# A change to a kernel

A Trainium2 kernel in raw Bass. Each change is traced through the code before it is run; then its result is given, and at the end why.

## The inputs

The reference program's inputs, by name, type and shape:

~~~text
x: float32 [4, 256, 256]
ctx_1024: float32 [4, 256, 128]
g_xattn: float32 [1]
g_ffn: float32 [1]
L0_xattn_in_proj_w: float32 [256, 128]
L0_xattn_conv_w: float32 [256, 1, 4]
L0_xattn_conv_b: float32 [256]
L0_xattn_x_proj_w: float32 [40, 256]
L0_xattn_dt_proj_w: float32 [256, 8]
L0_xattn_dt_proj_b: float32 [256]
L0_xattn_A_log: float32 [256, 16]
L0_xattn_D: float32 [256]
L0_ffn_w13: float32 [1408, 256]
L0_ffn_w2: float32 [256, 704]
L0_ffn_norm_w: float32 [704]
~~~

## The kernel

This version passes the check below. Parts that the changes do not touch are left out, as marked.

~~~python
import concourse.bass as bass
from concourse import mybir
from contextlib import ExitStack
fp32 = mybir.dt.float32
bf16 = mybir.dt.bfloat16
ALU = mybir.AluOpType
ACT = mybir.ActivationFunctionType
AX = mybir.AxisListType
P = 128
BATCH, L, DI = 4, 256, 256
DM = 128
NS, RANK, TAPS = 16, 8, 4
HALVES = DI // P
GN = 4
NG = NS // GN
HID = 704
HPAD = 768
FB = HPAD // P
UC = HID // 2
EPS = 1e-5
MAGIC = 1.5 * 2.0 ** 23
SMALL = 2.0 ** -8
CLAMP = 2.0 ** 60
BANK = 512
NWORK = 3
WARM = (8, 10)
NWP = 9
GT = 4
TICKS = GT * NG
CORE = [
# ... lines 31 to 34 left out
def tiles(b, i):
    return range(i, i + 1) if b == BATCH - 1 else range(HALVES)
def group(b, i):
    if b == BATCH - 1:
        return P * (i // 2), P, 2 * GN * (i % 2), 2 * GN
    return 0, L, GN * i, GN
def chain(b):
# ... lines 42 to 78 left out
    for i in range(HALVES):
        steps += [("iqT", i, "pe", 37.5 + i), ("iqT", i, "act", 38 + i), ("down", i, "pe", 39 + 0.5 * i),
                  ("final", i, "dve", 40 + 0.5 * i)]
    return steps
ONCE = [("warm", 0, "pe", -30), ("winT", 0, "pe", -29), ("winT", 0, "act", -28), ("xpwT", 0, "pe", -14.8),
        ("xpwT", 0, "act", -14.5), ("dtwT", 0, "pe", -14.4), ("dtwT", 0, "dve", -14), ("nega", 0, "act", -14.2),
        ("warm", 1, "pe", -13.5), ("diag", 0, "pool", -3)]
ONCE += [("sel", 0, "act", -16), ("xstat", 0, "dve", 1), ("xrs", 0, "act", 2), ("gates", 0, "dve", 3)]
for _i in range(NWP):
    ONCE += [("w", _i, "pe", _i - 12), ("w_hi", _i, "act", _i - 11), ("w_res", _i, "dve", _i - 10),
             ("w_mid", _i, "act", _i - 9), ("w_lo", _i, "pool", _i - 8)]
FILLS = {
    "winT": [("winT", "act")], "xpwT": [("xpwT", "act")], "dtwT": [("dtwT", "dve")], "w": [("w_res", "dve")],
    "ctxT": [("ctxT", "act")], "inproj": [("conv", "dve")], "xdbl": [("split", "dve")], "dtproj": [("absx", "act")],
    "yT": [("x1", "dve")], "xqT": [("xqT", "act")], "up": [("relu", "act"), ("gate", "dve")],
    "iqT": [("iqT", "act"), ("iqT", "act")], "down": [("final", "dve")],
}
def schedule():
    timed = [(t, name, e, 0, i) for name, i, e, t in ONCE]
    for b in range(BATCH):
        for name, i, e, t in chain(b):
            timed.append((TICKS * b + t, name, e, b, i))
        for g in range(NG):
            for name, e, t in CORE:
                timed.append((TICKS * b + GT * g + t, name, e, b, g))
    timed.sort(key=lambda s: s[0])
    return {e: [(name, b, i) for _, name, en, b, i in timed if en == e] for e in ("pe", "act", "dve", "pool")}
ORDER = schedule()
def number_banks():
    number = {}
    for name, b, i in ORDER["pe"]:
        for n in range(len(FILLS.get(name, []))):
            number[(name, b, i, n)] = len(number)
    by = [None] * len(number)
    for e in ("act", "dve"):
        count = 0
# ... lines 115 to 121 left out
WORK_AT, WORK_BY = number_banks()
def build(nc, a, out):
    ctx = ExitStack()
    with ctx:
        def sb(name, shape, dt=fp32):
            return ctx.enter_context(nc.sbuf_tensor(name, shape, dt))
        def sem(name):
            return ctx.enter_context(nc.semaphore(name))
# ... lines 130 to 147 left out
        normw = sb("normw", [P, HID])
# ... lines 149 to 164 left out
        du = sb("du", [P, 2, HALVES, L])
# ... lines 166 to 171 left out
        hb = sb("hb", [P, 3, HALVES, GN * L])
        cs = sb("cs", [P, 2, GN * L])
        edge = sb("edge", [P, HALVES, NS])
        carry = sb("carry", [P, HALVES, NS])
# ... lines 176 to 185 left out
        ru = sb("ru", [P, 2, HALVES, HPAD])
        gg = sb("gg", [P, 2, HALVES, HID])
        gw = sb("gw", [P, 2, HALVES, HID])
        ssq = sb("ssq", [P, BATCH, HALVES])
# ... lines 190 to 192 left out
        gam = sb("gam", [P, BATCH, HALVES])
        gc = sb("gc", [P, BATCH, HALVES])
        gos = sb("gos", [P, BATCH, HALVES])
        iqT = sb("iqT", [P, 2, HALVES, FB, P], bf16)
# ... lines 197 to 202 left out
        b_ps = ctx.enter_context(nc.psum_tensor("b_ps", [P, 2, BANK], fp32))
        c_ps = ctx.enter_context(nc.psum_tensor("c_ps", [P, 2, BANK], fp32))
        y_ps = ctx.enter_context(nc.psum_tensor("y_ps", [P, HALVES, L], fp32))
        w_ps = ctx.enter_context(nc.psum_tensor("w_ps", [P, NWORK, BANK], fp32))
        l_ctx0, l_ctx, l_win, l_conv, l_xpw, l_dtw, l_dtb, l_alog, l_x, l_w13, l_w2, l_nw, l_g, l_d = (
            sem(n) for n in ("l_ctx0", "l_ctx", "l_win", "l_conv", "l_xpw", "l_dtw", "l_dtb", "l_alog", "l_x",
                             "l_w13", "l_w2", "l_nw", "l_g", "l_d"))
# ... lines 210 to 212 left out
        pool_c = sem("pool_c")
        sel_ok = sem("sel_ok")
        work_full = sem("work_full")
        free = {"act": sem("work_free_act"), "dve": sem("work_free_dve")}
        winT_ok, dtwT_ok, nega_ok, gexp_ok = (sem(n) for n in ("winT_ok", "dtwT_ok", "nega_ok", "gexp_ok"))
        gates_ok, xmv_ok, xrs_ok = (sem(n) for n in ("gates_ok", "xmv_ok", "xrs_ok"))
        ctxT_ok, conv_e, clamp_ok, sig_ok, u_ok = (
            sem(n) for n in ("ctxT_ok", "conv_e", "clamp_ok", "sig_ok", "u_ok"))
        dtlow_ok, bcs_ok, abs_ok, q_ok, ql_ok, lw_ok, lns_ok, dt_ok, du_ok = (
            sem(n) for n in ("dtlow_ok", "bcs_ok", "abs_ok", "q_ok", "ql_ok", "lw_ok", "lns_ok", "dt_ok", "du_ok"))
        rr_ok, cubic_ok, soft_ok = (sem(n) for n in ("rr_ok", "cubic_ok", "soft_ok"))
        zn_ok, ze_ok, sz_ok = (sem(n) for n in ("zn_ok", "ze_ok", "sz_ok"))
        b_full, b_free, c_full, cs_ok = (sem(n) for n in ("b_full", "b_free", "c_full", "cs_ok"))
        dA_zero, dA_ok, scan_ok, hc_ok, red_ok = (sem(n) for n in ("dA_zero", "dA_ok", "scan_ok", "hc_ok", "red_ok"))
        edge_x, edge_ok, carry_ok, cut_ok = (sem(n) for n in ("edge_x", "edge_ok", "carry_ok", "cut_ok"))
        diag_ok, yz_ok = (sem(n) for n in ("diag_ok", "yz_ok"))
        fmv_ok, frs_ok, finv_ok, xqm_ok, xqT_ok = (
            sem(n) for n in ("fmv_ok", "frs_ok", "finv_ok", "xqm_ok", "xqT_ok"))
        gg_ok, gw_ok, ssq_ok = (sem(n) for n in ("gg_ok", "gw_ok", "ssq_ok"))
        gv_ok, grs_ok, iq_ok = (
            sem(n) for n in ("gv_ok", "grs_ok", "iq_ok"))
        stored = [sem("stored0"), sem("stored1")]
        whi_ok, wmid_ok, wlo_ok = (sem(n) for n in ("whi_ok", "wmid_ok", "wlo_ok"))
        block = ctx.enter_context(nc.Block())
        def bank(name, b, i, n=0):
            return w_ps[:, WORK_AT[(name, b, i, n)] % NWORK, :]
        def full(name, b, i, n=0):
            return WORK_AT[(name, b, i, n)] + 1
        def emptied(name, b, i, n=0):
            return WORK_BY[WORK_AT[(name, b, i, n)]][1]
        def tokens(b, i):
            return slice(P * tiles(b, i)[0], P * (tiles(b, i)[-1] + 1))
        def summed(b, i):
            return NG // 2 * (i + 1) if b == BATCH - 1 else NG
        def states(buf, b, i):
            return buf.rearrange("p (n l) -> p n l", l=group(b, i)[1])
        def wp_cols(i):
            if i < 6:
                kh, c0 = i // 3, (i % 3) * BANK
                n = min(BANK, 2 * HID - c0)
                return n, [w13T[:, s, kh, c0:c0 + n] for s in range(3)]
            c0 = (i - 6) * BANK
            return BANK, [w2T[:, s, c0:c0 + BANK] for s in range(3)]
        def products(eng, E, name, b, i):
            p = b % 2
            if name == "u":
                eng.wait_ge(sig_ok, b + 1)
                if b >= 2:
                    eng.wait_ge(yz_ok, b - 1)
                E.tensor_tensor(u[:, p], xc[:, :], sg[:, :], ALU.mult).then_inc(u_ok, 1)
            elif name == "cubic":
                eng.wait_ge(rr_ok, b + 1)
                E.tensor_tensor(rr[:, :], rr[:, :], q[:, :], ALU.mult).then_inc(cubic_ok, 1)
            elif name == "dtadd":
                eng.wait_ge(soft_ok, b + 1)
                eng.wait_ge(free["act"], emptied("dtproj", b, i))
                E.tensor_tensor(dt[:, p], xs[:, :], lw[:, :], ALU.add).then_inc(dt_ok, 1)
            elif name == "du":
                eng.wait_ge(dt_ok, b + 1)
                E.tensor_tensor(du[:, p], dt[:, p], u[:, p], ALU.mult).then_inc(du_ok, 1)
            elif name == "gated":
                eng.wait_ge(free["dve"], emptied("up", b, 2 * i + 1, 1))
                E.tensor_tensor(gg[:, p, i], gg[:, p, i], ru[:, p, i, 0:HID], ALU.mult).then_inc(gg_ok, 1)
                eng.wait_ge(gg_ok, HALVES * b + i + 1)
                if b + i == 0:
                    eng.wait_ge(l_nw, 16)
                E.tensor_tensor(gw[:, p, i], gg[:, p, i], normw[:, :], ALU.mult).then_inc(gw_ok, 1)
        @block.sync
        def _(sp):
            ctx_v = a["ctx_1024"].rearrange("b (h p) d -> p (b h) d", p=P)
            x_v = a["x"].rearrange("b (h p) l -> p b h l", p=P)
            xp = a["L0_xattn_x_proj_w"]
            def small(t, n):
                with nc.allow_non_contiguous_dma("one column of channels per half"):
                    return sp.dma_start(t[:, :], a["L0_xattn_" + n].rearrange("(h p) -> p h", p=P))
            sp.dma_start(ctx_in[:, 0:HALVES, :], ctx_v[:, 0:HALVES, :]).then_inc(l_ctx0, 16)
            sp.dma_start(win_in[:, :, :], a["L0_xattn_in_proj_w"].rearrange("(h p) d -> p h d", p=P)).then_inc(l_win, 16)
            sp.dma_start(convw[:, :, :], a["L0_xattn_conv_w"].rearrange("(h p) o k -> p h (o k)", p=P)).then_inc(l_conv, 16)
            small(convb, "conv_b").then_inc(l_conv, 16)
            sp.wait_ge(pool_k, 3)
            sp.dma_start(xpw_in[0:RANK, :], xp[0:RANK, :]).then_inc(l_xpw, 16)
            for r in range(1, 4):
                sp.dma_start(xpw_in[32 * r:32 * r + 2 * NS, :], xp[RANK:RANK + 2 * NS, :]).then_inc(l_xpw, 16)
            sp.dma_start(dtw_in[:, :, :], a["L0_xattn_dt_proj_w"].rearrange("(h p) r -> p h r", p=P)).then_inc(l_dtw, 16)
            small(dtb, "dt_proj_b").then_inc(l_dtb, 16)
            sp.dma_start(nega[:, :, :], a["L0_xattn_A_log"].rearrange("(h p) n -> p h n", p=P)).then_inc(l_alog, 16)
            sp.dma_start(w13_in[:, :, :], a["L0_ffn_w13"].rearrange("(t p) d -> p t d", p=P)).then_inc(l_w13, 16)
            sp.dma_start(w2_in[:, :, 0:HID], a["L0_ffn_w2"].rearrange("(h p) f -> p h f", p=P)).then_inc(l_w2, 16)
            sp.dma_start(ctx_in[:, HALVES:, :], ctx_v[:, HALVES:, :]).then_inc(l_ctx, 16)
            sp.dma_start(x[:, :], x_v).then_inc(l_x, 16)
            for i, n in enumerate(("g_xattn", "g_ffn")):
                sp.dma_start(gtmp[:, i:i + 1], a[n].unsqueeze(0).broadcast_to([P, 1])).then_inc(l_g, 16)
            small(dskip, "D").then_inc(l_d, 16)
            sp.dma_start(normw[:, :], a["L0_ffn_norm_w"].unsqueeze(0).broadcast_to([P, HID])).then_inc(l_nw, 16)
            out_v = out.rearrange("b (h p) d -> b h p d", p=P)
            for t in range(BATCH * HALVES):
                sp.wait_ge(free["dve"], emptied("down", t // HALVES, t % HALVES))
                sp.dma_start(out_v[t // HALVES, t % HALVES], fin[:, t % 2, :]).then_inc(stored[t % 2], 16)
            for t in range(2):
                sp.wait_ge(stored[t], 16 * BATCH * HALVES // 2)
        @block.gpsimd
        def _(pool):
            n = [0]
            def link(ins):
                n[0] += 1
                ins.then_inc(pool_c, 1)
                pool.wait_ge(pool_c, n[0])
            nc.gpsimd.memset(identf[:, :], 0.0).then_inc(pool_k, 1)
            nc.gpsimd.memset(pick[:, :], 0.0).then_inc(pool_k, 1)
            nc.gpsimd.memset(xpw_in[:, :], 0.0).then_inc(pool_k, 1)
            nc.gpsimd.memset(lnsmall[:, :], SMALL)
            pool.wait_ge(pool_k, 3)
            nc.gpsimd.affine_select(out=identf[:, :], in_=identf[:, :], compare_op=ALU.not_equal, fill=1.0, base=0,
                                    pattern=[[-1, P]], channel_multiplier=1).then_inc(pool_k, 1)
            for r in range(1, 4):
                link(nc.gpsimd.affine_select(out=pick[:, :], in_=pick[:, :], compare_op=ALU.not_equal, fill=1.0,
                                             base=-32 * r, pattern=[[-1, 2 * NS]], channel_multiplier=1))
            nc.gpsimd.memset(w2_in[:, :, HID:HPAD], 0.0).then_inc(pool_k, 1)
            nc.gpsimd.memset(dA[:, :, :, :, 0:1], 0.0).then_inc(dA_zero, 1)
            for name, b, i in ORDER["pool"]:
                p = b % 2
                k = b * NG + i
                if name in ("u", "cubic", "dtadd", "du", "gated"):
                    products(pool, nc.gpsimd, name, b, i)
                elif name == "sz":
                    pool.wait_ge(ze_ok, b + 1)
                    nc.gpsimd.tensor_tensor(ze[:, p], zn[:, :], ze[:, p], ALU.mult).then_inc(sz_ok, 1)
                elif name in ("out0", "out1"):
                    h = int(name[-1])
                    if h == 0:
                        pool.wait_ge(cs_ok, 2 * (k + 1))
                    pool.wait_ge(scan_ok, HALVES * k + h + 1)
                    if b == BATCH - 1 and i < 2:
                        s0, sn = group(b, i)[2:]
                        if i == 0 and h == 0:
                            pool.wait_ge(edge_ok, 1)
                        nc.gpsimd.tensor_tensor(carry[:, h, s0:s0 + sn], states(hb[:, k % 3, h], b, i)[:, :, P - 1],
                                                edge[:, h, s0:s0 + sn], ALU.mult).then_inc(carry_ok, 1)
                        pool.wait_ge(carry_ok, HALVES * i + h + 1)
                    nc.gpsimd.tensor_tensor(hb[:, k % 3, h], hb[:, k % 3, h], cs[:, k % 2], ALU.mult).then_inc(hc_ok, 1)
                elif name == "diag":
                    pool.wait_ge(l_d, 16)
                    for h in range(HALVES):
                        nc.gpsimd.tensor_scalar(diag[:, h], identf[:, :], dskip[:, h:h + 1], None,
                                                ALU.mult).then_inc(diag_ok, 1)
                elif name == "w_lo":
                    n_, parts = wp_cols(i)
                    pool.wait_ge(wmid_ok, i + 1)
                    nc.gpsimd.tensor_tensor(parts[2], wres[:, i % 3, 0:n_], parts[1], ALU.subtract).then_inc(wlo_ok, 1)
        @block.scalar
        def _(act):
            n = [0]
            act_fn = nc.scalar.activation
            def link(ins):
                n[0] += 1
                ins.then_inc(act_k, 1)
                act.wait_ge(act_k, n[0])
# ... lines 370 to 372 left out
            for name, b, i in ORDER["act"]:
                p = b % 2
                k = b * NG + i
                if name == "winT":
                    act.wait_ge(work_full, full("winT", 0, 0))
                    act_fn(winT[:, :], bank("winT", 0, 0)[:, 0:DI], ACT.Copy).then_inc(free["act"], 1)
                elif name == "xpwT":
                    act.wait_ge(work_full, full("xpwT", 0, 0))
                    act_fn(xpwT[:, :, :].rearrange("p h m -> p (h m)"), bank("xpwT", 0, 0)[:, 0:DI],
                           ACT.Copy).then_inc(free["act"], 1)
                elif name == "nega":
                    act.wait_ge(l_alog, 16)
# ... lines 385 to 388 left out
                elif name == "ctxT":
                    act.wait_ge(work_full, full("ctxT", b, i))
                    act_fn(ctxT[:, p], bank("ctxT", b, i)[:, 0:L], ACT.Copy).then_inc(free["act"], 1)
                elif name == "sigm0":
                    act.wait_ge(free["dve"], emptied("inproj", b, i))
                    act_fn(sg[:, :], xc[:, :], ACT.Exp, scale=-1.0).then_inc(conv_e, 1)
                elif name == "sigm1":
# ... lines 396 to 398 left out
                elif name == "absx":
# ... lines 400 to 406 left out
                    for h in range(HALVES):
                        last = act_fn(xs[:, h], d_ps[:, h], ACT.Relu, bias=dtb[:, h:h + 1])
                    last.then_inc(free["act"], 1)
                    act.wait_ge(abs_ok, b + 1)
                    act_fn(q[:, :], q[:, :], ACT.Exp, scale=-1.0).then_inc(q_ok, 1)
# ... lines 412 to 427 left out
                elif name in ("decay0", "decay1"):
# ... lines 429 to 432 left out
                    if k >= 2:
                        act.wait_ge(scan_ok, HALVES * (k - 2) + h + 1)
                    l0, ln, s0, sn = group(b, i)
                    dA_g = states(dA[:, k % 2, h].rearrange("p n l -> p (n l)"), b, i)
                    if b == BATCH - 1 and i < 2:
                        act_fn(dA_g[:, :, 0], pick[:, 0:sn], ACT.Copy, scale=0.0).then_inc(cut_ok, 1)
                    for s in range(sn):
                        last = act_fn(dA_g[:, s, 1:ln], dt[:, p, h, l0 + 1:l0 + ln], ACT.Exp,
                                      scale=nega[:, h, s0 + s:s0 + s + 1])
                    last.then_inc(dA_ok, 1)
                elif name == "edge":
                    act.wait_ge(edge_x, HALVES)
                    act_fn(edge[:, :, :], edge[:, :, :], ACT.Exp).then_inc(edge_ok, 1)
                elif name == "c_copy":
                    if k >= 2:
                        act.wait_ge(hc_ok, HALVES * (k - 1))
                    for c in range(2):
                        act.wait_ge(c_full, 2 * k + c + 1)
                        act_fn(cs[:, k % 2, c * BANK:(c + 1) * BANK], c_ps[:, c, :], ACT.Copy).then_inc(cs_ok, 1)
                elif name == "rs1":
                    act.wait_ge(fmv_ok, b + i + 1)
                    ts = slice(tiles(b, i)[0], tiles(b, i)[-1] + 1)
                    link(act_fn(frs[:, b, ts], fs[:, b, ts], ACT.Ln))
                    act_fn(fsd[:, b, ts], frs[:, b, ts], ACT.Exp, scale=0.5)
                    act_fn(frs[:, b, ts], frs[:, b, ts], ACT.Exp, scale=-0.5).then_inc(frs_ok, 1)
                elif name == "xqT":
                    act.wait_ge(work_full, full("xqT", b, i))
                    ts = slice(tiles(b, i)[0], tiles(b, i)[-1] + 1)
                    x_ps = bank("xqT", b, i).rearrange("p (k h t) -> p k h t", k=HALVES, h=HALVES)
                    act_fn(xqT[:, :, ts, :], x_ps[:, :, ts, :], ACT.Copy, bias=-MAGIC).then_inc(free["act"], 1)
                elif name == "relu":
                    h, c = i // 2, i % 2
                    act.wait_ge(work_full, full("up", b, i, 0))
                    act.wait_ge(finv_ok, b + 1 + (h if b == BATCH - 1 else 0))
                    act_fn(ru[:, p, h, c * UC:(c + 1) * UC], bank("up", b, i, 0)[:, 0:UC], ACT.Relu,
                           scale=finv[:, b, h:h + 1]).then_inc(free["act"], 1)
                elif name == "square":
                    act.wait_ge(gg_ok, HALVES * b + i + 1)
                    act_fn(ru[:, p, i, 0:HID], gg[:, p, i], ACT.Square, accum_out=ssq[:, b, i:i + 1]).then_inc(ssq_ok, 1)
                elif name == "rs2":
                    act.wait_ge(gv_ok, b + 1 + i)
                    hs = slice(i, i + 1) if b == BATCH - 1 else slice(0, HALVES)
                    link(act_fn(grs[:, b, hs], gv[:, b, hs], ACT.Ln))
                    act_fn(gsd[:, b, hs], grs[:, b, hs], ACT.Exp, scale=0.5)
                    act_fn(grs[:, b, hs], grs[:, b, hs], ACT.Exp, scale=-0.5).then_inc(grs_ok, 1)
                elif name == "iqT":
                    for c in range(2):
                        act.wait_ge(work_full, full("iqT", b, i, c))
                        act_fn(iqT[:, p, i, 3 * c:3 * c + 3, :].rearrange("p f t -> p (f t)"),
                               bank("iqT", b, i, c)[:, 0:3 * P], ACT.Copy, bias=-MAGIC).then_inc(free["act"], 1)
                elif name == "w_hi":
                    n_, parts = wp_cols(i)
                    act.wait_ge(work_full, full("w", 0, i))
                    act_fn(parts[0], bank("w", 0, i)[:, 0:n_], ACT.Copy).then_inc(whi_ok, 1)
                elif name == "w_mid":
                    n_, parts = wp_cols(i)
                    act.wait_ge(free["dve"], emptied("w", 0, i))
                    act_fn(parts[1], wres[:, i % 3, 0:n_], ACT.Copy).then_inc(wmid_ok, 1)
        @block.vector
        def _(dve):
            V = nc.vector
            n = [0]
            famx, gamx = {}, {}
            def link(ins):
                n[0] += 1
                ins.then_inc(dve_k, 1)
                dve.wait_ge(dve_k, n[0])
            def mark(ins):
                n[0] += 1
                ins.then_inc(dve_k, 1)
                return n[0]
            def newton(y, v, t):
                link(V.tensor_tensor(t, y, y, ALU.mult))
                link(V.tensor_tensor(t, t, v, ALU.mult))
                link(V.tensor_scalar(t, t, -0.5, 1.5, ALU.mult, ALU.add))
                link(V.tensor_tensor(y, y, t, ALU.mult))
            for name, b, i in ORDER["dve"]:
                p = b % 2
                k = b * NG + i
                if name in ("u", "cubic", "dtadd", "du", "gated"):
                    products(dve, V, name, b, i)
                elif name == "dtwT":
                    dve.wait_ge(work_full, full("dtwT", 0, 0))
                    V.tensor_copy(dtwT[:, :], bank("dtwT", 0, 0)[0:RANK, 0:DI]).then_inc(free["dve"], 1)
                elif name == "conv":
                    dve.wait_ge(work_full, full("inproj", b, i))
                    if b == 0:
                        dve.wait_ge(l_conv, 32)
                    h_ps = bank("inproj", b, i).rearrange("p (h l) -> p h l", h=HALVES)
                    at = [0] * HALVES
                    for h in range(HALVES):
                        at[h] = mark(V.tensor_scalar(xc[:, h], h_ps[:, h], convw[:, h, TAPS - 1:TAPS],
                                                     convb[:, h:h + 1], ALU.mult, ALU.add))
                    for s in range(1, TAPS):
                        for h in range(HALVES):
# ... lines 528 to 531 left out
                            if s < TAPS - 1 or h == 0:
                                at[h] = mark(last)
                    last.then_inc(free["dve"], 1)
                elif name == "clamp":
                    dve.wait_ge(conv_e, b + 1)
                    V.tensor_scalar(sg[:, :], sg[:, :], CLAMP, None, ALU.min).then_inc(clamp_ok, 1)
                elif name == "split":
                    x_ps = bank("xdbl", b, i)[:, 0:L]
                    dve.wait_ge(work_full, full("xdbl", b, i))
                    V.tensor_copy(dtlow[:, p], x_ps[0:RANK, :]).then_inc(dtlow_ok, 1)
                    link(V.tensor_copy(bcs[:, p], x_ps))
                    V.tensor_tensor(bcr[:, :], x_ps, bcs[:, p], ALU.subtract).then_inc(free["dve"], 1)
                    dve.wait_ge(free["dve"], emptied("xdbl", b, i))
                    link(V.tensor_copy(bcs[64:P, p], bcr[64:P, :]))
                    V.tensor_tensor(bcs[96:P, p], bcr[96:P, :], bcs[96:P, p], ALU.subtract).then_inc(bcs_ok, 1)
                elif name == "series":
                    dve.wait_ge(q_ok, b + 1)
                    V.tensor_scalar(lw[:, :], q[:, :], SMALL, None, ALU.max).then_inc(ql_ok, 1)
                    dve.wait_ge(ql_ok, b + 1)
                    link(V.tensor_scalar(q[:, :], q[:, :], SMALL, None, ALU.min))
# ... lines 552 to 561 left out
                elif name == "edge":
                    dve.wait_ge(nega_ok, 1)
                    dve.wait_ge(dt_ok, b + 1)
                    for h in range(HALVES):
                        V.tensor_scalar(edge[:, h], nega[:, h], dt[:, p, h, P:P + 1], None, ALU.mult).then_inc(edge_x, 1)
                elif name == "xstat":
                    dve.wait_ge(l_x, 16)
# ... lines 569 to 573 left out
                    dve.wait_ge(dve_k, at)
                    V.tensor_scalar(xt1[:, :], xmv[:, :, 1], EPS, None, ALU.add).then_inc(xmv_ok, 1)
                elif name == "gates":
                    dve.wait_ge(xrs_ok, 1)
# ... lines 578 to 589 left out
                elif name in ("mix0", "mix1"):
# ... lines 591 to 594 left out
                    if k >= 3:
                        dve.wait_ge(red_ok, HALVES * (k - 3) + h + 1)
                    l0, ln, s0, sn = group(b, i)
                    V.tensor_tensor(states(hb[:, k % 3, h], b, i), states(b_ps[:, :, :].rearrange("p c m -> p (c m)"), b, i),
                                    du[:, p, h, l0:l0 + ln].unsqueeze(1).broadcast_to([P, sn, ln]),
                                    ALU.mult).then_inc(b_free, 1)
                elif name in ("scan0", "scan1"):
                    h = int(name[-1])
                    if k == 0:
                        dve.wait_ge(dA_zero, 1)
                    dve.wait_ge(dA_ok, HALVES * k + h + 1)
                    dve.wait_ge(b_free, HALVES * k + h + 1)
                    if b == BATCH - 1 and i >= 2:
                        s0, sn = group(b, i)[2:]
                        first_col = states(hb[:, k % 3, h], b, i)[:, :, 0]
                        dve.wait_ge(carry_ok, HALVES * (i - 2) + h + 1)
                        link(V.tensor_tensor(first_col, first_col, carry[:, h, s0:s0 + sn], ALU.add))
                    V.tensor_tensor_scan(hb[:, k % 3, h], dA[:, k % 2, h].rearrange("p n l -> p (n l)"),
                                         hb[:, k % 3, h], 0.0, ALU.mult, ALU.add).then_inc(scan_ok, 1)
                elif name == "yz":
                    dve.wait_ge(red_ok, HALVES * (NG * b + summed(b, i)))
                    dve.wait_ge(sz_ok, b + 1)
                    l = tokens(b, i)
                    V.tensor_tensor(yz[:, p, :, l], y_ps[:, :, l], ze[:, p, :, l], ALU.mult).then_inc(yz_ok, 1)
                elif name == "x1":
# ... lines 620 to 622 left out
                    V.scalar_tensor_tensor(out=xb, in0=bank("yT", b, i)[:, 0:(t1 - t0) * DI], scalar=gates[:, 0:1], in1=xb,
                                           op0=ALU.mult, op1=ALU.add).then_inc(free["dve"], 1)
                    dve.wait_ge(free["dve"], emptied("yT", b, i))
                    for h in range(t0, t1):
                        at = mark(V.bn_stats(fstat[:, h], x[:, b, h]))
# ... lines 628 to 630 left out
                    dve.wait_ge(dve_k, at)
                    V.tensor_scalar(fs[:, b, t0:t1], fmv[:, b, t0:t1, 1], EPS, None, ALU.add).then_inc(fmv_ok, 1)
                    for h in range(t0, t1):
                        at = mark(V.tensor_scalar(xn[:, h], x[:, b, h], fmv[:, b, h, 0:1], None, ALU.subtract))
# ... lines 635 to 647 left out
                    V.tensor_tensor(finv[:, b, ts], fam[:, b, ts], frs[:, b, ts], ALU.mult).then_inc(finv_ok, 1)
                elif name == "gate":
                    h, c = i // 2, i % 2
                    dve.wait_ge(work_full, full("up", b, i, 1))
                    dve.wait_ge(free["act"], emptied("up", b, i, 0))
                    V.scalar_tensor_tensor(out=gg[:, p, h, c * UC:(c + 1) * UC], in0=bank("up", b, i, 1)[:, 0:UC],
                                           scalar=finv[:, b, h:h + 1], in1=ru[:, p, h, c * UC:(c + 1) * UC],
                                           op0=ALU.mult, op1=ALU.mult).then_inc(free["dve"], 1)
                elif name == "absmax":
                    dve.wait_ge(gw_ok, HALVES * b + i + 1)
                    at = mark(V.tensor_reduce(gam[:, b, i:i + 1], gw[:, p, i], AX.X, ALU.max, apply_absolute_value=True))
                    if b == BATCH - 1 or i == HALVES - 1:
                        hs = slice(i, i + 1) if b == BATCH - 1 else slice(0, HALVES)
                        dve.wait_ge(ssq_ok, HALVES * b + i + 1)
                        V.tensor_scalar(gv[:, b, hs], ssq[:, b, hs], 1.0 / HID, EPS, ALU.mult, ALU.add).then_inc(gv_ok, 1)
                        dve.wait_ge(dve_k, at)
                        gamx[b, i if b == BATCH - 1 else 0] = mark(V.tensor_scalar(gam[:, b, hs], gam[:, b, hs], 1.0 / 127.0, None, ALU.mult))
                elif name == "scale2":
                    hs = slice(i, i + 1) if b == BATCH - 1 else slice(0, HALVES)
                    dve.wait_ge(grs_ok, b + 1 + i)
                    dve.wait_ge(dve_k, gamx[b, i])
                    link(V.scalar_tensor_tensor(out=gt[:, b, hs], in0=gsd[:, b, hs], scalar=1e-5 / 127.0,
                                                in1=gam[:, b, hs], op0=ALU.mult, op1=ALU.max))
                    link(V.reciprocal(gc[:, b, hs], gt[:, b, hs]))
                    if b == 0:
                        link(V.memset(ru[:, :, :, HID:HPAD], MAGIC))
                elif name == "outscale":
                    hs = slice(i, i + 1) if b == BATCH - 1 else slice(0, HALVES)
                    newton(grs[:, b, hs], gv[:, b, hs], gos[:, b, hs])
                    link(V.scalar_tensor_tensor(out=gos[:, b, hs], in0=gt[:, b, hs], scalar=gates[:, 1:2],
                                                in1=grs[:, b, hs], op0=ALU.mult, op1=ALU.mult))
                elif name == "quant2":
                    V.tensor_scalar(ru[:, p, i, 0:HID], gw[:, p, i], gc[:, b, i:i + 1], MAGIC, ALU.mult, ALU.add).then_inc(iq_ok, 1)
                elif name == "final":
                    t = HALVES * b + i
# ... lines 683 to 685 left out
                    V.scalar_tensor_tensor(out=fin[:, t % 2], in0=bank("down", b, i)[:, 0:L], scalar=gos[:, b, i:i + 1],
                                           in1=x[:, b, i], op0=ALU.mult, op1=ALU.add).then_inc(free["dve"], 1)
                elif name == "w_res":
                    n_, parts = wp_cols(i)
# ... lines 690 to 692 left out
                    V.tensor_tensor(wres[:, i % 3, 0:n_], bank("w", 0, i)[:, 0:n_], parts[0],
                                    ALU.subtract).then_inc(free["dve"], 1)
        @block.tensor
        def _(pe):
            T = nc.tensor
            def claim(name, b, i, n=0):
                w = WORK_AT[(name, b, i, n)]
                if w >= NWORK:
                    who, count = WORK_BY[w - NWORK]
                    pe.wait_ge(free[who], count)
                return bank(name, b, i, n)
            for name, b, i in ORDER["pe"]:
# ... lines 705 to 731 left out
                elif name == "ctxT":
                    pe.wait_ge(l_ctx0 if b == 0 else l_ctx, 16)
                    ps = claim(name, b, i)
                    for h in range(HALVES):
                        last = T.transpose(ps[:, h * P:(h + 1) * P], ctx_in[:, HALVES * b + h, :], identf[:, :])
                    last.then_inc(work_full, 1)
                elif name == "inproj":
                    pe.wait_ge(free["act"], emptied("ctxT", b, i))
                    if b == 0:
                        pe.wait_ge(free["act"], emptied("winT", 0, 0))
                    ps = claim(name, b, i)
                    for h in range(HALVES):
                        last = T.matmul(ps[:, h * L:(h + 1) * L], winT[:, h * P:(h + 1) * P], ctxT[:, p], start=True, stop=True)
                    last.then_inc(work_full, 1)
                elif name == "xdbl":
                    pe.wait_ge(u_ok, b + 1)
                    if b == 0:
                        pe.wait_ge(free["act"], emptied("xpwT", 0, 0))
                    ps = claim(name, b, i)
                    for h in range(HALVES):
                        last = T.matmul(ps[:, 0:L], xpwT[:, h], u[:, p, h], start=(h == 0), stop=(h == HALVES - 1))
                    last.then_inc(work_full, 1)
                elif name == "dtproj":
                    pe.wait_ge(dtlow_ok, b + 1)
                    if b == 0:
                        pe.wait_ge(free["dve"], emptied("dtwT", 0, 0))
                    ps = claim(name, b, i)
                    for h in range(HALVES):
# ... lines 760 to 773 left out
                elif name == "bc_c":
# ... lines 775 to 778 left out
                    for c in range(2):
                        if k:
                            pe.wait_ge(cs_ok, 2 * (k - 1) + c + 1)
                        for s in range(sn // 2):
                            last = T.matmul(c_ps[:, c, s * ln:(s + 1) * ln], sel[:, NS + s0 + sn // 2 * c + s],
# ... lines 784 to 789 left out
                        pe.wait_ge(yz_ok, b + i)
                    pe.wait_ge(u_ok, b + 1)
                    l = tokens(b, i)
                    for h in range(HALVES):
                        T.matmul(y_ps[:, h, l], diag[:, h], u[:, p, h, l], start=(h == 0), stop=False,
                                 skip_group_check=True)
                elif name in ("sum0", "sum1"):
                    h = int(name[-1])
                    l0, ln, s0, sn = group(b, i)
                    pe.wait_ge(hc_ok, HALVES * k + h + 1)
                    for s in range(sn):
                        last = T.matmul(y_ps[:, h, l0:l0 + ln], identf[:, :], hb[:, k % 3, h, s * ln:(s + 1) * ln],
                                        start=False, stop=(s0 + s == NS - 1), skip_group_check=True)
                    last.then_inc(red_ok, 1)
                elif name == "yT":
                    pe.wait_ge(yz_ok, b + i + 1)
                    ps = claim(name, b, i)
                    for n, t in enumerate(tiles(b, i)):
                        for h in range(HALVES):
# ... lines 809 to 819 left out
                elif name == "up":
                    h, c = i // 2, i % 2
                    pe.wait_ge(free["act"], emptied("xqT", b, h if b == BATCH - 1 else 0))
                    if b == 0 and i == 0:
                        pe.wait_ge(wlo_ok, NWP)
                    for j in range(2):
                        ps = claim(name, b, i, j)
                        c0 = j * HID + c * UC
                        for kh in range(HALVES):
                            for s in range(3):
                                last = T.matmul(ps[:, 0:UC], xqT[:, kh, h, :], w13T[:, s, kh, c0:c0 + UC],
                                                start=(kh == 0 and s == 0), stop=(kh == 1 and s == 2))
                        last.then_inc(work_full, 1)
                elif name == "iqT":
                    pe.wait_ge(iq_ok, HALVES * b + i + 1)
                    for c in range(2):
                        ps = claim(name, b, i, c)
                        for f in range(3):
                            last = T.transpose(ps[:, f * P:(f + 1) * P], ru[:, p, i, (3 * c + f) * P:(3 * c + f + 1) * P],
                                               identf[:, :])
                        last.then_inc(work_full, 1)
                elif name == "down":
                    ps = claim(name, b, i)
                    pe.wait_ge(free["act"], emptied("iqT", b, i, 1))
                    for f in range(FB):
                        for s in range(3):
                            last = T.matmul(ps[:, 0:DI], iqT[:, p, i, f, :], w2T[:, s, f * DI:(f + 1) * DI],
                                            start=(f == 0 and s == 0), stop=(f == FB - 1 and s == 2))
                    last.then_inc(work_full, 1)
                elif name == "w":
                    ps = claim(name, b, i)
                    if i < 6:
                        pe.wait_ge(l_w13, 16)
                        kh, t0 = i // 3, (i % 3) * 4
                        for t in range(t0, min(t0 + 4, 11)):
                            last = T.transpose(ps[:, (t - t0) * P:(t - t0 + 1) * P], w13_in[:, t, kh * P:(kh + 1) * P],
                                               identf[:, :])
                    else:
                        pe.wait_ge(l_w2, 16)
                        pe.wait_ge(pool_k, 5)
# ... lines 860 to 863 left out
def kernel(**inputs):
# ... lines 865 to 869 left out
    for name, v in inputs.items():
        v = np.ascontiguousarray(v)
        arrays["in_" + name] = v
        args[name] = nc.dram_tensor("in_" + name, v.shape, mybir.dt.from_np(v.dtype), kind="ExternalInput").ap()
    out = nc.dram_tensor("out", (BATCH, L, DI), fp32, kind="ExternalOutput").ap()
# ... lines 875 to 878 left out
~~~

## The check

Each version is built for the chip and then run in the instruction-level simulator with its race detector on. The run must end, and the outputs must be finite and agree with the reference within bounds. A version can fail by a data race, a semaphore race, a deadlock, NaN or inf, wrong values, a read of memory that it has not written, or a refusal by the build. The simulator fills memory that was never written with NaN and refuses most reads of bytes that still belong to an earlier tile.

## Change 1, to the kernel above

~~~diff
--- before.py
+++ after.py
@@ -87,6 +87,7 @@
 for _i in range(NWP):
     ONCE += [("w", _i, "pe", _i - 12), ("w_hi", _i, "act", _i - 11), ("w_res", _i, "dve", _i - 10),
              ("w_mid", _i, "act", _i - 9), ("w_lo", _i, "pool", _i - 8)]
+PRODUCTS = ("u", "cubic", "dtadd", "du", "out0", "out1", "gated")
 FILLS = {
     "winT": [("winT", "act")], "xpwT": [("xpwT", "act")], "dtwT": [("dtwT", "dve")], "w": [("w_res", "dve")],
     "ctxT": [("ctxT", "act")], "inproj": [("conv", "dve")], "xdbl": [("split", "dve")], "dtproj": [("absx", "act")],
@@ -100,6 +101,8 @@
             timed.append((TICKS * b + t, name, e, b, i))
         for g in range(NG):
             for name, e, t in CORE:
+                if (b, g, name) == (BATCH - 1, NG - 1, "out1"):
+                    e = "dve"
                 timed.append((TICKS * b + GT * g + t, name, e, b, g))
     timed.sort(key=lambda s: s[0])
     return {e: [(name, b, i) for _, name, en, b, i in timed if en == e] for e in ("pe", "act", "dve", "pool")}
@@ -223,12 +226,13 @@
         rr_ok, cubic_ok, soft_ok = (sem(n) for n in ("rr_ok", "cubic_ok", "soft_ok"))
         zn_ok, ze_ok, sz_ok = (sem(n) for n in ("zn_ok", "ze_ok", "sz_ok"))
         b_full, b_free, c_full, cs_ok = (sem(n) for n in ("b_full", "b_free", "c_full", "cs_ok"))
-        dA_zero, dA_ok, scan_ok, hc_ok, red_ok = (sem(n) for n in ("dA_zero", "dA_ok", "scan_ok", "hc_ok", "red_ok"))
+        dA_zero, dA_ok, scan_ok, red_ok = (sem(n) for n in ("dA_zero", "dA_ok", "scan_ok", "red_ok"))
+        hc_ok = [sem("hc_ok0"), sem("hc_ok1")]
         edge_x, edge_ok, carry_ok, cut_ok = (sem(n) for n in ("edge_x", "edge_ok", "carry_ok", "cut_ok"))
         diag_ok, yz_ok = (sem(n) for n in ("diag_ok", "yz_ok"))
         fmv_ok, frs_ok, finv_ok, xqm_ok, xqT_ok = (
             sem(n) for n in ("fmv_ok", "frs_ok", "finv_ok", "xqm_ok", "xqT_ok"))
-        gg_ok, gw_ok, ssq_ok = (sem(n) for n in ("gg_ok", "gw_ok", "ssq_ok"))
+        gg_ok, gw_ok, ssq_ok = ([sem(n + str(t)) for t in range(HALVES)] for n in ("gg_ok", "gw_ok", "ssq_ok"))
         gv_ok, grs_ok, iq_ok = (
             sem(n) for n in ("gv_ok", "grs_ok", "iq_ok"))
         stored = [sem("stored0"), sem("stored1")]
@@ -260,6 +264,17 @@
                 if b >= 2:
                     eng.wait_ge(yz_ok, b - 1)
                 E.tensor_tensor(u[:, p], xc[:, :], sg[:, :], ALU.mult).then_inc(u_ok, 1)
+            elif name in ("out0", "out1"):
+                k, h = b * NG + i, int(name[-1])
+                eng.wait_ge(cs_ok, 2 * (k + 1))
+                eng.wait_ge(scan_ok, HALVES * k + h + 1)
+                if b == BATCH - 1 and i < 2:
+                    s0, sn = group(b, i)[2:]
+                    eng.wait_ge(edge_ok, 1)
+                    E.tensor_tensor(carry[:, h, s0:s0 + sn], states(hb[:, k % 3, h], b, i)[:, :, P - 1],
+                                    edge[:, h, s0:s0 + sn], ALU.mult).then_inc(carry_ok, 1)
+                    eng.wait_ge(carry_ok, HALVES * i + h + 1)
+                E.tensor_tensor(hb[:, k % 3, h], hb[:, k % 3, h], cs[:, k % 2], ALU.mult).then_inc(hc_ok[h], 1)
             elif name == "cubic":
                 eng.wait_ge(rr_ok, b + 1)
                 E.tensor_tensor(rr[:, :], rr[:, :], q[:, :], ALU.mult).then_inc(cubic_ok, 1)
@@ -272,11 +287,10 @@
                 E.tensor_tensor(du[:, p], dt[:, p], u[:, p], ALU.mult).then_inc(du_ok, 1)
             elif name == "gated":
                 eng.wait_ge(free["dve"], emptied("up", b, 2 * i + 1, 1))
-                E.tensor_tensor(gg[:, p, i], gg[:, p, i], ru[:, p, i, 0:HID], ALU.mult).then_inc(gg_ok, 1)
-                eng.wait_ge(gg_ok, HALVES * b + i + 1)
-                if b + i == 0:
-                    eng.wait_ge(l_nw, 16)
-                E.tensor_tensor(gw[:, p, i], gg[:, p, i], normw[:, :], ALU.mult).then_inc(gw_ok, 1)
+                E.tensor_tensor(gg[:, p, i], gg[:, p, i], ru[:, p, i, 0:HID], ALU.mult).then_inc(gg_ok[i], 1)
+                eng.wait_ge(gg_ok[i], b + 1)
+                eng.wait_ge(l_nw, 16)
+                E.tensor_tensor(gw[:, p, i], gg[:, p, i], normw[:, :], ALU.mult).then_inc(gw_ok[i], 1)
         @block.sync
         def _(sp):
             ctx_v = a["ctx_1024"].rearrange("b (h p) d -> p (b h) d", p=P)
@@ -332,24 +346,11 @@
             for name, b, i in ORDER["pool"]:
                 p = b % 2
                 k = b * NG + i
-                if name in ("u", "cubic", "dtadd", "du", "gated"):
+                if name in PRODUCTS:
                     products(pool, nc.gpsimd, name, b, i)
                 elif name == "sz":
                     pool.wait_ge(ze_ok, b + 1)
                     nc.gpsimd.tensor_tensor(ze[:, p], zn[:, :], ze[:, p], ALU.mult).then_inc(sz_ok, 1)
-                elif name in ("out0", "out1"):
-                    h = int(name[-1])
-                    if h == 0:
-                        pool.wait_ge(cs_ok, 2 * (k + 1))
-                    pool.wait_ge(scan_ok, HALVES * k + h + 1)
-                    if b == BATCH - 1 and i < 2:
-                        s0, sn = group(b, i)[2:]
-                        if i == 0 and h == 0:
-                            pool.wait_ge(edge_ok, 1)
-                        nc.gpsimd.tensor_tensor(carry[:, h, s0:s0 + sn], states(hb[:, k % 3, h], b, i)[:, :, P - 1],
-                                                edge[:, h, s0:s0 + sn], ALU.mult).then_inc(carry_ok, 1)
-                        pool.wait_ge(carry_ok, HALVES * i + h + 1)
-                    nc.gpsimd.tensor_tensor(hb[:, k % 3, h], hb[:, k % 3, h], cs[:, k % 2], ALU.mult).then_inc(hc_ok, 1)
                 elif name == "diag":
                     pool.wait_ge(l_d, 16)
                     for h in range(HALVES):
@@ -445,7 +446,8 @@
                     act_fn(edge[:, :, :], edge[:, :, :], ACT.Exp).then_inc(edge_ok, 1)
                 elif name == "c_copy":
                     if k >= 2:
-                        act.wait_ge(hc_ok, HALVES * (k - 1))
+                        for h in range(HALVES):
+                            act.wait_ge(hc_ok[h], k - 1)
                     for c in range(2):
                         act.wait_ge(c_full, 2 * k + c + 1)
                         act_fn(cs[:, k % 2, c * BANK:(c + 1) * BANK], c_ps[:, c, :], ACT.Copy).then_inc(cs_ok, 1)
@@ -467,8 +469,9 @@
                     act_fn(ru[:, p, h, c * UC:(c + 1) * UC], bank("up", b, i, 0)[:, 0:UC], ACT.Relu,
                            scale=finv[:, b, h:h + 1]).then_inc(free["act"], 1)
                 elif name == "square":
-                    act.wait_ge(gg_ok, HALVES * b + i + 1)
-                    act_fn(ru[:, p, i, 0:HID], gg[:, p, i], ACT.Square, accum_out=ssq[:, b, i:i + 1]).then_inc(ssq_ok, 1)
+                    act.wait_ge(gg_ok[i], b + 1)
+                    act_fn(ru[:, p, i, 0:HID], gg[:, p, i], ACT.Square,
+                           accum_out=ssq[:, b, i:i + 1]).then_inc(ssq_ok[i], 1)
                 elif name == "rs2":
                     act.wait_ge(gv_ok, b + 1 + i)
                     hs = slice(i, i + 1) if b == BATCH - 1 else slice(0, HALVES)
@@ -509,7 +512,7 @@
             for name, b, i in ORDER["dve"]:
                 p = b % 2
                 k = b * NG + i
-                if name in ("u", "cubic", "dtadd", "du", "gated"):
+                if name in PRODUCTS:
                     products(dve, V, name, b, i)
                 elif name == "dtwT":
                     dve.wait_ge(work_full, full("dtwT", 0, 0))
@@ -654,14 +657,14 @@
                                            scalar=finv[:, b, h:h + 1], in1=ru[:, p, h, c * UC:(c + 1) * UC],
                                            op0=ALU.mult, op1=ALU.mult).then_inc(free["dve"], 1)
                 elif name == "absmax":
-                    dve.wait_ge(gw_ok, HALVES * b + i + 1)
+                    dve.wait_ge(gw_ok[i], b + 1)
                     at = mark(V.tensor_reduce(gam[:, b, i:i + 1], gw[:, p, i], AX.X, ALU.max, apply_absolute_value=True))
                     if b == BATCH - 1 or i == HALVES - 1:
                         hs = slice(i, i + 1) if b == BATCH - 1 else slice(0, HALVES)
-                        dve.wait_ge(ssq_ok, HALVES * b + i + 1)
+                        dve.wait_ge(ssq_ok[i], b + 1)
                         V.tensor_scalar(gv[:, b, hs], ssq[:, b, hs], 1.0 / HID, EPS, ALU.mult, ALU.add).then_inc(gv_ok, 1)
                         dve.wait_ge(dve_k, at)
-                        gamx[b, i if b == BATCH - 1 else 0] = mark(V.tensor_scalar(gam[:, b, hs], gam[:, b, hs], 1.0 / 127.0, None, ALU.mult))
+                        gamx[b, hs.start] = mark(V.tensor_scalar(gam[:, b, hs], gam[:, b, hs], 1.0 / 127.0, None, ALU.mult))
                 elif name == "scale2":
                     hs = slice(i, i + 1) if b == BATCH - 1 else slice(0, HALVES)
                     dve.wait_ge(grs_ok, b + 1 + i)
@@ -796,7 +799,7 @@
                 elif name in ("sum0", "sum1"):
                     h = int(name[-1])
                     l0, ln, s0, sn = group(b, i)
-                    pe.wait_ge(hc_ok, HALVES * k + h + 1)
+                    pe.wait_ge(hc_ok[h], k + 1)
                     for s in range(sn):
                         last = T.matmul(y_ps[:, h, l0:l0 + ln], identf[:, :], hb[:, k % 3, h, s * ln:(s + 1) * ln],
                                         start=False, stop=(s0 + s == NS - 1), skip_group_check=True)
@@ -840,8 +843,9 @@
                         last.then_inc(work_full, 1)
                 elif name == "down":
                     ps = claim(name, b, i)
-                    pe.wait_ge(free["act"], emptied("iqT", b, i, 1))
                     for f in range(FB):
+                        if f % 3 == 0:
+                            pe.wait_ge(free["act"], emptied("iqT", b, i, f // 3))
                         for s in range(3):
                             last = T.matmul(ps[:, 0:DI], iqT[:, p, i, f, :], w2T[:, s, f * DI:(f + 1) * DI],
                                             start=(f == 0 and s == 0), stop=(f == FB - 1 and s == 2))
~~~

### Trace

1. The hunks in order.
 - `PRODUCTS` is a new tuple that also names out0 and out1.
 - `schedule` moves step ("out1", b=3, g=3) from pool to dve.
 - `hc_ok` becomes two semaphores, one per half. `gg_ok`, `gw_ok` and `ssq_ok` also become one per half.
 - The out0/out1 body moves into `products`, with cs_ok and edge_ok waited on in every case; the pool copy is removed.
 - `gated` waits on l_nw every time.
 - c_copy, square, absmax and sum use the new names.
 - `gamx` is keyed by `hs.start`.
 - `down` waits for its iqT halves at f=0 and f=3.

2. Semaphore supply: four single semaphores become eight, which is four more. The Trainium skill gives 256 per core, and the printed names come to roughly a hundred. No tile is added. This closes.

3. `down`: the FB=6 trips wait at f=0 on `emptied("iqT", b, i, 0)` and at f=3 on `emptied("iqT", b, i, 1)`. ACT's step c=0 writes `iqT[:, p, i, 0:3]` and c=1 writes 3:6, each with its own free["act"] increment. FILLS lists two act entries for iqT, so both keys exist. Blocks f=0..2 are read after the first count and 3..5 after the second. This closes.

4. `gated`: gg_ok[i] reaches b+1 at batch b, since each half has one increment per batch. The second multiply reads gg after that wait. `square` waits on the same count and then overwrites ru, which the first multiply has finished reading. The l_nw wait for 16 stays true after its first satisfaction. This closes for every b.

5. `absmax`: for b<3 and i=1, hs is 0:2, so ssq[:, b, 0] is read while only ssq_ok[1] >= b+1 is awaited. The old count 2b+2 covered both halves. Can column 0 still be unwritten? Both squares are ACT instructions. Square 0 precedes square 1, provided chain, whose lines are partly left out, keeps the halves in order. The Trainium skill calls ScalarE a strict FIFO. The kernel also lets one last ACT increment cover earlier ACT writes, as `last.then_inc(dA_ok, 1)` does for all of a group's columns. On the printed lines no fault follows here. For b=3 each half reads only its own column.

6. `gamx`: hs.start is i for b=3 and 0 otherwise, exactly the former key. This closes.

7. Legality of the moved out1: `E.tensor_tensor(hb[:, k % 3, h], hb[:, k % 3, h], cs[:, k % 2], ALU.mult)` at k=15 uses hb slot 0 and cs slot 1. All three operands are fp32 in SBUF, [128, 1024], starting at partition 0. VectorE may do this, and same-quadrant inputs avoid the hang that the Trainium skill describes for two SBUF inputs. The output coincides exactly with the first input, and tensor_tensor has no two-port mode.

8. Data order of the moved step: DVE waits on cs_ok >= 32 and scan_ok >= 32. The first means that both c_copy halves of k=15 have landed; the second, that scan1 of k=15 has completed. The wait also covers the same-engine read after write. Pool's out0 at k=15 touches hb[:, 0, 0], a different half, and only reads cs. PE's sum1 at k=15 waits on hc_ok[1] >= 16. No data conflict appears. The carry branch is not taken, since i=3.

9. Deadlock: could DVE wait in out1 for work queued behind it? cs_ok 32 needs bc_c and c_copy of k=15, and scan1 of k=15 is a DVE step. The moved step keeps its time in the sorted list, and its producers likely precede it there. yz(3,1) depends on sum1, which depends on out1. CORE is left out, but nothing printed closes a cycle.

10. Who increments hc_ok[1]? Pool does for k=0..14, so counts 1..15; DVE adds one for k=15. Sum1 at k=14 waits on hc_ok[1] >= 15, meaning pool's out1 at k=14. Can DVE's increment be the fifteenth while pool's k=14 multiply is unfinished? The two run on different engines, so only a chain of waits can order them.

11. Test the waits in front of DVE's out1.
 - cs_ok >= 32 leads to c_copy k=15, which waits on hc_ok[h] >= 14: pool's k=13, not k=14.
 - scan1 k=15 waits on carry_ok >= 4: the carry of i=1, k=13 again.
 - scan1 also waits on dA_ok >= 32; decay1 k=15 waits on scan_ok for k=13.
 - b_free >= 32 leads to mix1 k=15, which waits on red_ok >= 26: sum1 of k=12.
 - yz(3,0) waits on red_ok >= 28: k=13.
 None names out1 of k=14.

12. Could a queue supply the edge? If PE issues sum1 k=14 before bc_c k=15, then c_full would order pool's k=14 first. The CORE times are left out. cs has two slots, and c_copy at k waits only for out at k-2. That double buffering is useful just when copy k can run while out k-1 is in progress, which argues that bc_c 15 precedes sum1 14. Another possible edge is a DVE absmax for batch 2 that waits on a pool gated queued after out1 k=14; chain's engines and times are left out too. Neither is established.

13. Without such an edge, a concrete run is: scans 14 and 15 finish on DVE, and c_copy 15 finishes after pool's k=13. Pool is still in out1 of k=14. DVE runs out1 of k=15 and raises hc_ok[1] from 14 to 15. PE's wait for 15 passes, and sum1 k=14 reads hb slot 2 half 1 before or during pool's multiply. The wait can be met by either engine's increment. Splitting hc_ok by half separates out0 from out1 but leaves this hand-over inside half 1.

14. Weighing: every other place closes on printed lines. The remaining fault is the shared count of hc_ok[1] between pool k=14 and DVE k=15, which no printed wait orders. A left-out schedule position could still order it, so it is likely but not certain. It would be met first as a wait satisfiable by different increments, with the data race on hb as its consequence. The forecast is a semaphore race.

Verdict before the run: it fails with a semaphore race (chance of passing: 40 in 100).

### Result

The version failed with a semaphore race.

~~~text
SemaphoreRace: DVE (I-1583) increments semaphore 158:hc_ok1 from 15 to 16 and is not ordered after PE (I-2618)'s wait for it >= 15, which can be met by Pool (I-293) (incremented it to 15) and also by this update: on hardware the wait may pass after either.
~~~

## Trying a fix

Step 13 found it: PE's wait for `hc_ok1` >= 15 belongs to sum1 of k=14, Pool's increment to 15 is out1 of k=14, and DVE's 15 to 16 is the moved out1. DVE must first await count 15, ordering its increment after all counted ones.

~~~diff
--- before.py
+++ after.py
@@ -269,4 +269,6 @@
                 eng.wait_ge(cs_ok, 2 * (k + 1))
                 eng.wait_ge(scan_ok, HALVES * k + h + 1)
+                if (b, i, h) == (BATCH - 1, NG - 1, 1):
+                    eng.wait_ge(hc_ok[h], k)
                 if b == BATCH - 1 and i < 2:
                     s0, sn = group(b, i)[2:]
~~~

At k=15 DVE waits for 15, which only Pool's fifteen increments can supply, so its own increment follows every one that PE's wait counts. The step stays on DVE, and no semaphore or tile is added. The new edge could deadlock if Pool needed a later DVE step before out1 of k=14, but Pool's step lies four ticks earlier in the sorted schedule. A second fault around the per-half counts or the left-out chain remains possible, though the printed lines suggest none. Chance of passing: 86 in 100.

The patched version passed the check.

The run confirms that the wait in front of DVE's moved step closes the fault in the simulator; the patched version was not run on a chip. The patch cures it with more order than the data needs: the two multiplies use different `hb` slots, and their overlap is given up, while the move itself stays. "DVE must first await count 15" is too strong: a separate semaphore for DVE's step, awaited by its sum1, would also serve.

## Why change 1 failed

For a wait for at least a count, an increment that the wait did not count is safe when it is ordered after the wait, or after the increments that the wait counted. The moved step had neither order behind it. In the kernel before, Pool alone raised `hc_ok`, for both halves in turn, so its queue order kept the counts apart. On a chip the Trainium skill states that engines run in parallel and synchronize only through semaphores, so a stale `hb` could be read there; not run.

The trace in hindsight. Steps 10, 11 and 13 decided it, and the values in step 11 hold when recounted.

Step 1 is false on one point: `edge_ok` is not waited on in every case, but only inside the carry branch, at b=3 with i below 2, for both halves. Step 2 counts loosely: the printed semaphore names come to about eighty, not a hundred. Neither slip touches the verdict.

Step 12 rested on left-out times in CORE and chain. The result settles that DVE's increment was ordered neither after PE's wait nor after the increments that the wait counted. Step 5 rested on the left-out order in chain, and step 9 on the left-out CORE, so step 14 is false where it says that every other place closes on printed lines. The patched version keeps the left-out lines, and in the simulator both doubts close. The trace named no second fault, and the run of the patched version showed none.

To carry over. When one step of a counted series moves to another engine, check that each wait on the shared semaphore can be met only by the increment it means, or that every increment which a wait does not count, the new engine's or the old engine's, is ordered after that wait or after the increments which that wait counts.
